# A change to a kernel

A Trainium2 kernel in raw Bass. Each change is traced through the code before it is run; then its result is given, and at the end why.

## The inputs

From the reference program:

~~~python
kernel_name = 'mk_xattn_ffn_d1_seqx_r4_0f6130'
~~~

The reference program's inputs, by name, type and shape:

~~~text
x: float32 [64, 128, 256]
ctx_768: float32 [64, 128, 192]
mask_BxS2_bk0: bool [64, 128]
L0_xattn_ln_x_g: float32 [192]
L0_xattn_ln_x_b: float32 [192]
L0_xattn_ln_l_g: float32 [256]
L0_xattn_ln_l_b: float32 [256]
L0_xattn_qn_g: float32 [64]
L0_xattn_kn_g: float32 [64]
L0_xattn_Wq: float32 [256, 256]
L0_xattn_Wkv: float32 [512, 192]
L0_xattn_Wlkv: float32 [512, 256]
L0_xattn_Wo: float32 [256, 256]
L0_xattn_bo: float32 [256]
L0_ffn_router_weight: float32 [32, 256]
L0_ffn_router_bias: float32 [32]
L0_ffn_gate_w: float32 [32, 128, 256]
L0_ffn_up_w: float32 [32, 128, 256]
L0_ffn_down_w: float32 [32, 256, 128]
L0_ffn_shared_gate_w: float32 [256, 256]
L0_ffn_shared_up_w: float32 [256, 256]
L0_ffn_shared_down_w: float32 [256, 256]
~~~

## The kernel

This version passes the check below. Parts that the changes do not touch are left out, as marked.

~~~python
import concourse.bass as bass
from concourse import mybir
from contextlib import ExitStack
P = 128
NB, D, DC = 64, 256, 192
H, DH = 4, 64
E, I, TOPK, NG = 32, 128, 4, 4
UNITS = NB // 2
T = NB * P
ROW = D + 2
TILES = (T * TOPK + E * (P - 1)) // P
SLOTS = 8
TILES = -(-TILES // SLOTS) * SLOTS
FILL = 4
NPT = -(-TILES // P)
KC = DC - P
LN_EPS, RMS_EPS = 1e-5, 1e-8
SCALE, ROUTE_SCALE = DH ** -0.5, 2.5
NEG = 1e30
BIG = 3e38
NOWHERE = T * TOPK + 7
class Unit:
    def __init__(self, i, par):
        self.i, self.par = i, par
        self.n = 2 * i + par
    def __add__(self, d):
        q, r = divmod(self.par + d, 2)
        return Unit(self.i + q, r)
    def exists(self):
        return 0 <= self.n < UNITS
def ge(eng, sem, value):
    if value > 0:
        eng.wait_ge(sem, value)
def upto(value, cap):
    return min(value, cap)
def at(start, n):
    return slice(start, start + n) if isinstance(start, int) else bass.ds(start, n)
def in_order(step, n):
    for s in range(n):
        step(Unit(s // 2, s % 2))
RSQRT_STEPS = 8
N_LINKS = 3 + RSQRT_STEPS
G_LINKS, R_LINKS = 8, 13
B_LINKS, A_LINKS, S_LINKS = 4, 7, 10
BLANK_UNIT = 16 * 2 * TOPK // FILL
CONSTS = 26
MADE = 16
DESTS = 16
EARLY = 7
IN_ARENA = 4
ER_DEPTH = 4
def build(nc, x, ctx, mask, ln_x_g, ln_x_b, ln_l_g, ln_l_b, qn_g, kn_g, wq, wkv, wlkv, wo, bo,
          rw, rb, gate, up, down, sgate, sup, sdown, out):
    fp32, bf16, i32, u8 = mybir.dt.float32, mybir.dt.bfloat16, mybir.dt.int32, mybir.dt.uint8
    ALU, ACT, AX = mybir.AluOpType, mybir.ActivationFunctionType, mybir.AxisListType.X
    lists = nc.dram_tensor("lists", [TILES * P, ROW], fp32).ap()
    expert_out = nc.dram_tensor("expert_out", [T * TOPK, D], fp32).ap()
    with ExitStack() as c:
        def sb(name, shape, dt=fp32):
            return c.enter_context(nc.sbuf_tensor(name, shape, dt))
        def pb(name, shape):
            return c.enter_context(nc.psum_tensor(name, shape, fp32))
        def sem(name):
            return c.enter_context(nc.semaphore(name))
# ... lines 65 to 72 left out
        def part(*shape):
            n = 1
            for s in shape:
                n *= s
            v = arena[:, used[0]:used[0] + n]
            used[0] += n
            if len(shape) == 1:
                return v
            names = "abcd"[:len(shape)]
            return v.rearrange(f"p ({' '.join(names)}) -> p {' '.join(names)}",
                               **dict(zip(names, shape)))
# ... lines 84 to 91 left out
        sq = part(2, 3 * D)
        raw = part(2, 3 * D)
        qT = part(2, 2, 2, P)
        kT = part(4, 2, 2 * P)
        probs = part(2, H, 2 * P)
        probsT = part(2, 2, H * P)
        oT = part(D)
        vv = part(4 * 2, H, DH)
        spare = used[0]
        pay_mid = part(2, TOPK, ROW)
        late = 2 * E + 2 * 2 * P + 2 * TOPK * E + 2 * TOPK * ROW
        assert used[0] <= E * 3 * D - late, (used[0], E * 3 * D - late)
        used[0] = E * 3 * D - late
        w_r = part(2, E)
        n1T = part(2, 2 * P)
        wj = part(2, TOPK, E)
        pay_last = part(2, TOPK, ROW)
        early = E - -(-late // D)
        w_gu = arena[:, 0:E * 2 * D].rearrange("p (e k n) -> p e k n", e=E, k=2)
        w_dn = arena[:, E * 2 * D:E * 3 * D].rearrange("p (e n) -> p e n", e=E)
        pay = sb("pay", [P, 4, TOPK, ROW])
        mask_u8 = sb("mask_u8", [1, 4, 2, P], u8)
        mask_row = sb("mask_row", [1, 2, 2, P], bf16)
        ones_row = sb("ones_row", [1, P], bf16)
        ones_sq = sb("ones_sq", [P, P], bf16)
        tri = sb("tri", [P, P], bf16)
        gl, bl = sb("gl", [P, 2]), sb("bl", [P, 2])
        gx, bx = sb("gx", [P, 3]), sb("bx", [P, 3])
        gqk = sb("gqk", [P, 3])
        bo_b = sb("bo_b", [P, D])
        rb_b = sb("rb_b", [P, 1, E])
        stats = sb("stats", [P, 6, 6])
        mv = sb("mv", [P, 6, 2])
        va, ra, nb = sb("va", [P, 30]), sb("ra", [P, 30]), sb("nb", [P, 6])
        ry, rt = sb("ry", [P, 30]), sb("rt", [P, 30])
        nmax = sb("nmax", [P, 2, H])
        den, rden = sb("den", [P, 2, H]), sb("rden", [P, 2, H])
        esc = sb("esc", [P, 2, E])
        sc = sb("sc", [P, 2, E])
        sfc = sb("sfc", [P, 2, E])
        g8 = sb("g8", [P, 2, NG, 8])
        gs = sb("gs", [P, 2, 10])
        gr = sb("gr", [P, 2, 10])
        m8 = sb("m8", [P, 2, 8])
        gm = sb("gm", [P, 2, NG])
# ... lines 137 to 142 left out
        before = sb("before", [P, 2, E], bf16)
# ... lines 144 to 175 left out
        made = sem("made")
        shared_in = sem("shared_in")
        gains = sem("gains")
        loaded = [sem("loaded0"), sem("loaded1")]
        mask_ready = sem("mask_ready")
        hats, xhat = sem("hats"), sem("xhat")
# ... lines 182 to 200 left out
        biased = sem("biased")
# ... lines 202 to 208 left out
        rows = pay.rearrange("p a k n -> p (a k) n")
# ... lines 210 to 231 left out
        def scaling(j):
            heads = raw[:, j, :].rearrange("p (g d) -> p g d", d=DH)
            return (heads, heads,
                    ra[:, 6 + 12 * j:18 + 12 * j].rearrange("p (g o) -> p g o", o=1).to_broadcast([P, 12, DH]))
        def paid(u):
            if u.n == UNITS - 1:
                return pay_last
            return pay_mid if u.n % 3 == 1 else pay[:, 0:2] if u.n % 3 == 0 else pay[:, 2:4]
        def slots(u):
            return slot[:, 3 if u.n == UNITS - 1 else u.n % 3]
        def n1_bank(u):
            return ps[2] if (u + 2).exists() else ps[0]
        def rank_bank(u):
            return ps[0] if (u + 3).exists() else ps[4]
        def scattered(b, units):
            return 16 * 2 * TOPK * len(range(b, units, 3))
        def arrived(t):
            return 16 * (t // SLOTS + 1)
        def left(t):
            return 16 * (t // SLOTS)
        def rsqrt(link, y, v, g, t):
            link(nc.vector.tensor_scalar(g.bitcast(i32), v.bitcast(i32), -0.5, float(0x5f3759df), ALU.mult, ALU.add))
            link(nc.vector.tensor_tensor(t, g, g, ALU.mult))
            link(nc.vector.tensor_tensor(t, t, v, ALU.mult))
            link(nc.vector.scalar_tensor_tensor(t, t, -10.0 / 3.0, t, ALU.add, ALU.mult))
            link(nc.vector.scalar_tensor_tensor(g, t, 5.0, g, ALU.add, ALU.mult))
            link(nc.vector.scalar_tensor_tensor(t, g, -27.0 / 1024.0, g, ALU.mult, ALU.mult))
            link(nc.vector.tensor_tensor(t, t, v, ALU.mult))
            link(nc.vector.scalar_tensor_tensor(y, t, 9.0 / 16.0, g, ALU.add, ALU.mult))
        def col(v, a, b):
            return v[a:b].rearrange("(p o) -> p o", o=1)
        def wide(v):
            return v.rearrange("(a n) -> a n", a=1).to_broadcast([P, v.shape[0]])
        er = arena[:, 0:ER_DEPTH * 2 * TOPK * D].rearrange("p (a j k n) -> p a j k n", a=ER_DEPTH, j=2, k=TOPK)
        used[0] = ER_DEPTH * 2 * TOPK * D
        esum, e2 = part(2, D), part(2, 2, D)
        res = part(2, 2, D)
        late_set = [part(2 * D) for _ in range(4)]
        early_set = [arena[:, spare + n * 2 * D:spare + (n + 1) * 2 * D] for n in range(3)] + [flat_p[:, 0:2 * D]]
        flat_y = pay[:, 2:4].rearrange("p a k n -> p (a k n)")
        mid_set = [flat_y[:, n * 2 * D:(n + 1) * 2 * D] for n in range(4)]
        assert spare + 3 * 2 * D <= E * 3 * D - late
        def shared_set(u):
            return early_set if u < IN_ARENA else mid_set if u < EARLY else late_set
        def n1_of(u):
            return shared_set(u)[0].rearrange("p (j n) -> p j n", j=2)
        def n1T_of(u):
            return shared_set(u)[1].rearrange("p (k n) -> p k n", k=2)
        def gated(u):
            return shared_set(u)[2 + u % 2].rearrange("p (m n) -> p m n", m=2)
        @block.sync
        def _(sp):
            def load(u):
                ge(sp, hats, u.n - 1)
                ge(sp, mask_ready, u.n - 3)
                sp.dma_start(x1[:, at(2 * u.n, 2), :],
                             x[at(2 * u.n, 2)].rearrange("j p n -> p j n")).then_inc(loaded[u.par], 16)
                sp.dma_start(c_in[:, u.par], ctx[at(2 * u.n, 2)].rearrange("j p n -> p j n"))\
                  .then_inc(loaded[u.par], 16)
                sp.dma_start(mask_u8[0:1, u.n % 4], mask[0:1, at(2 * u.n, 2), :])\
                  .then_inc(loaded[u.par], 16)
            load(Unit(0, 0))
            for dst, src in (
                (w_lat[:, :, 0:D], wq.rearrange("(k p) n -> p k n", p=P)),
                (w_lat[:, :, D:3 * D], wlkv.rearrange("(k p) n -> p k n", p=P)),
                (w_ctx[:, 0, :], wkv[0:P, :]), (w_ctx[:, 1, :], wkv[KC:DC, :]),
                (w_ctx[0:KC, 2, :], wkv[P:DC, :]), (w_ctx[KC:P, 2, :], wkv[0:KC, :]),
                (w_o, wo.rearrange("(k p) n -> p k n", p=P)),
                (w_r, rw.rearrange("(k p) n -> p k n", p=P)),
                (gl[:, 0:1], col(ln_l_g, 0, P)), (gl[:, 1:2], col(ln_l_g, P, D)),
                (bl[:, 0:1], col(ln_l_b, 0, P)), (bl[:, 1:2], col(ln_l_b, P, D)),
                (gx[:, 0:1], col(ln_x_g, 0, P)), (gx[:, 1:2], col(ln_x_g, KC, DC)),
                (gx[0:KC, 2:3], col(ln_x_g, P, DC)), (gx[KC:P, 2:3], col(ln_x_g, 0, KC)),
                (bx[:, 0:1], col(ln_x_b, 0, P)), (bx[:, 1:2], col(ln_x_b, KC, DC)),
                (bx[0:KC, 2:3], col(ln_x_b, P, DC)), (bx[KC:P, 2:3], col(ln_x_b, 0, KC)),
                (gqk[0:DH, 1:2], col(qn_g, 0, DH)), (gqk[DH:P, 1:2], col(qn_g, 0, DH)),
                (gqk[0:DH, 2:3], col(kn_g, 0, DH)), (gqk[DH:P, 2:3], col(kn_g, 0, DH)),
                (bo_b[:, :], wide(bo)), (rb_b[:, 0, :], wide(rb)),
            ):
                sp.dma_start(dst, src).then_inc(consts, 16)
            load(Unit(0, 1))
            for dst, src in ((w_sg, sgate), (w_su, sup), (w_sd, sdown)):
                sp.dma_start(dst[:, :, :], src.rearrange("(k p) n -> p k n", p=P)).then_inc(shared_in, 16)
            def blank_pages(at_page, n, signal):
                for m in range(0, n, FILL):
                    sp.dma_start(lists[at((at_page + m) * P, FILL * P), :].rearrange("(p k) n -> p k n", p=P),
                                 pad[:, :, :]).then_inc(signal, 16)
            def blank_unit(u):
                ge(sp, blank[u.par], BLANK_UNIT * u.i)
                blank_pages(2 * TOPK * u.n + E, 2 * TOPK, blank[u.par])
            def spread_rows(u):
                sp.wait_ge(pay_x, 2 * u.n + 2)
                ge(sp, spread[u.par], 32 * u.i)
                for j in range(2):
                    sp.dma_start(paid(u)[:, j, 1:TOPK, 0:D],
                                 paid(u)[:, j, 0:1, 0:D].to_broadcast([P, TOPK - 1, D])).then_inc(spread[u.par], 16)
            def step(s):
                if (s + 3).exists():
                    load(s + 3)
                if s.exists():
                    blank_unit(s)
                if (s + -2).exists() and s.exists():
                    spread_rows(s + -2)
            sp.wait_ge(made, MADE)
            load(Unit(1, 0))
            blank_pages(0, E, blank_start)
# ... lines 338 to 349 left out
            def load_tile(t, n):
                ge(sp, xst_full, t - SLOTS + 1)
                ge(sp, dest_kept, t - SLOTS + 1)
                sp.dma_start(xs[n], lists[at(t * P, P), :]).then_inc(xs_in[n], 16)
            for t in range(TILES):
                load_tile(t, t % SLOTS)
# ... lines 356 to 360 left out
            er_d = expert_out.rearrange("(b p k) n -> p b k n", p=P, k=TOPK)
            out_d = out.rearrange("b p n -> p b n")
            def load_er(v):
                ge(sp, dC, v - ER_DEPTH + 1)
                sp.dma_start(er[:, v % ER_DEPTH], er_d[:, at(2 * v, 2)]).then_inc(er_in[v % ER_DEPTH], 16)
            def store(v):
                sp.wait_ge(res_done, v + 1)
                sp.dma_start(out_d[:, at(2 * v, 2), :], res[:, v % 2]).then_inc(stored[v % 2], 16)
            for v in range(ER_DEPTH):
                load_er(v)
            for v in range(UNITS):
                if v + ER_DEPTH < UNITS:
                    load_er(v + ER_DEPTH)
                store(v)
            for m in stored:
                sp.wait_ge(m, 16 * UNITS // 2)
        @block.gpsimd
        def _(pool):
            pool.memset(ident[:, :], 0.0).then_inc(q3, 1)
            pool.memset(tri[:, :], 0.0).then_inc(q3, 1)
            pool.memset(ones_sq[:, :], 1.0).then_inc(made, 1)
            pool.memset(ones_row[:, :], 1.0).then_inc(made, 1)
            pool.memset(ones_e[:, :], 1.0).then_inc(made, 1)
            pool.memset(va[:, :], 1.0).then_inc(made, 1)
            pool.memset(before[:, :, :], 0.0).then_inc(made, 1)
            pool.memset(gs[:, :, :], BIG).then_inc(made, 1)
            pool.memset(t36[:, :, :], BIG).then_inc(made, 1)
            pool.memset(pad[:, :, 0:D + 1], 0.0).then_inc(made, 1)
            pool.memset(pad[:, :, D + 1:ROW].bitcast(i32), NOWHERE).then_inc(made, 1)
            pool.memset(kept[:, :, :], 0.0).then_inc(made, 1)
            pool.memset(off[:, :, :], 0.0).then_inc(made, 1)
            pool.memset(given[:, :, :], 0.0).then_inc(made, 1)
            pool.iota(first[:, :], pattern=[[P * P, NPT]], base=0, channel_multiplier=P,
                      allow_small_or_imprecise_dtypes=True).then_inc(made, 1)
            pool.iota(place[:, :, :], pattern=[[P * TOPK, 2], [1, TOPK]], base=0,
                      channel_multiplier=TOPK).then_inc(made, 1)
            pool.wait_ge(q3, 2)
            pool.affine_select(out=ident[:, :], in_=ident[:, :], compare_op=ALU.not_equal, fill=1.0,
                               base=0, pattern=[[-1, P]], channel_multiplier=1).then_inc(made, 1)
            pool.affine_select(out=tri[:, :], in_=tri[:, :], compare_op=ALU.is_ge, fill=1.0,
                               base=0, pattern=[[-1, P]], channel_multiplier=1).then_inc(made, 1)
            pool.wait_ge(made, MADE)
            def mask_bias(u):
                ge(pool, loaded[u.par], 48 * (u.i + 1))
                ge(pool, s_full, 2 * (u.n - 1))
                pool.tensor_scalar(mask_row[0:1, u.par], mask_u8[0:1, u.n % 4],
                                   NEG, -NEG, ALU.mult, ALU.add).then_inc(mask_ready, 1)
            def add_bias(u):
                ge(pool, xhat, u.n + 1)
                ge(pool, s_full, 2 * u.n - 1)
                xu = x1[:, at(2 * u.n, 2), :]
                pool.tensor_tensor(xu, xu, bo_b[:, :].rearrange("p (o n) -> p o n", o=1).to_broadcast([P, 2, D]),
                                   ALU.add).then_inc(biased, 1)
            def places(u):
                ge(pool, pay_x, 2 * u.n + 2)
                pool.tensor_scalar(paid(u)[:, :, :, D + 1:ROW].bitcast(i32),
                                   place[:, :, :].rearrange("p j (k o) -> p j k o", o=1),
                                   float(u.n * 2 * P * TOPK), None, ALU.add).then_inc(placed, 1)
            def scatter_row(u, j, k):
                pool.indirect_dma_start(
                    lists, bass.IndirectOffsetOnAxis(ap=slots(u)[:, j, k:k + 1], axis=0),
                    paid(u)[:, j, k, :], None).then_inc(scat[u.n % 3], 16)
            def scatter_first(u):
                ge(pool, placed, u.n + 1)
                if (u + 2).exists():
                    pool.wait_ge(spread[u.par], 32 * (u.i + 1))
                ge(pool, rows_ready, u.n + 1)
                if u.n == 0:
# ... lines 429 to 452 left out
            def step(s):
                a, r = s + 1, s + -3
                if a.exists():
                    add_bias(a)
                    mask_bias(a)
                if (s + -4).exists():
                    scatter_second(s + -4)
                if r.exists():
                    places(r)
                    scatter_first(r)
# ... lines 463 to 466 left out
            def scatter_tile(t, n):
                pool.wait_ge(dest_kept, t + 1)
                pool.wait_ge(yy_done, t + 1)
                pool.indirect_dma_start(
                    expert_out, bass.IndirectOffsetOnAxis(ap=dest[:, t % DESTS, 1:2], axis=0),
                    yy[n], None, bounds_check=T * TOPK - 1, oob_is_err=False).then_inc(y_out[n], 16)
            for t in range(TILES):
                scatter_tile(t, t % SLOTS)
        @block.tensor
        def _(pe):
            pe.wait_ge(consts, 16 * CONSTS)
            pe.wait_ge(made, MADE)
            def turn_x(u):
                pe.wait_ge(xhat, u.n + 1)
                ge(pe, pc_free, 2 * u.n - 1)
                for j in range(2):
                    for k in range(2):
                        m = pe.transpose(ps[2][:, k * D + j * P:k * D + (j + 1) * P],
                                         x_hat[:, j, k * P:(k + 1) * P], ident[:, :])
                m.then_inc(t_x, 1)
            def turn_c(u):
                pe.wait_ge(hats, u.n + 1)
                ge(pe, pa_free, 2 * u.n)
                hat = c_hat.rearrange("p j n -> p (j n)")
                for q in range(3):
                    m = pe.transpose(ps[0][:, q * P:(q + 1) * P], hat[:, q * P:(q + 1) * P], ident[:, :])
                m.then_inc(t_c, 1)
            def turn_n1(u):
                pe.wait_ge(pay_x, 2 * u.n + 2)
                pe.wait_ge(e_q, upto(u.n + 3, UNITS))
                ge(pe, e_n, u.n)
                ge(pe, ranks_read, u.n - 1)
                bank = n1_bank(u)
                for j in range(2):
                    for k in range(2):
                        m = pe.transpose(bank[:, k * D + j * P:k * D + (j + 1) * P],
                                         paid(u)[:, j, 0, k * P:(k + 1) * P], ident[:, :])
                m.then_inc(t_n, 1)
            def project_q(u, j):
# ... lines 506 to 510 left out
                else:
                    pe.wait_ge(pa_free, 2 * u.n + 1)
                tok = slice(j * P, (j + 1) * P)
                for k in range(2):
                    m = pe.matmul(ps[0][:, :], lnT[:, k, tok], w_lat[:, k, 0:2 * D], start=k == 0, stop=k == 1)
                m.then_inc(pa_full, 1)
            def project_kv(u):
                pe.wait_ge(e_c, u.n + 1)
                ge(pe, e_q, u.n)
                ge(pe, y_done, 2 * u.n - 2)
                ge(pe, lg_exp, u.n - 2)
                for j in range(2):
                    pe.matmul(ps[2 - j][:, :], cT[:, 2 * j, :], w_ctx[:, j, :], start=True, stop=False)
                for j in range(2):
                    rows = slice(j * KC, (j + 1) * KC)
                    m = pe.matmul(ps[2 - j][:, :], cT[rows, 1, :], w_ctx[rows, 2, :], start=False, stop=True)
                m.then_inc(pb_full, 2)
            def project_v(u, j):
                pe.wait_ge(pb_free, 2 * u.n + j + 1)
                tok = slice(j * P, (j + 1) * P)
                for k in range(2):
                    m = pe.matmul(ps[2 - j][:, 0:D], lnT[:, k, tok], w_lat[:, k, 2 * D:3 * D],
                                  start=k == 0, stop=k == 1)
                m.then_inc(pc_full, 1)
            def turn_k(u, j):
                pe.wait_ge(scaled[j], u.n + 1)
                if j == 0:
                    pe.wait_ge(pc_free, 2 * u.n + 1)
                    pe.wait_ge(e_x, upto(u.n + 2, UNITS))
                else:
                    pe.wait_ge(e_c, upto(u.n + 2, UNITS))
                bank = ps[2 - 2 * j]
                for k in range(2):
                    pe.transpose(bank[:, k * D:k * D + P], raw[:, j, 2 * D + k * P:2 * D + (k + 1) * P], ident[:, :])
                    m = pe.transpose(bank[:, k * D + P:(k + 1) * D], raw[:, j, D + k * P:D + (k + 1) * P], ident[:, :])
                m.then_inc(t_k, 1)
            def turn_q(u):
                pe.wait_ge(scaled[1], u.n + 1)
                pe.wait_ge(e_k, 2 * u.n + 1)
                for k in range(2):
                    for j in range(2):
                        m = pe.transpose(ps[2][:, k * D + j * P:k * D + (j + 1) * P],
                                         raw[:, j, k * P:(k + 1) * P], ident[:, :])
                m.then_inc(t_q, 1)
            def scores(u, j):
                b = 2 * u.n + j
                pe.wait_ge(mask_ready, u.n + 1)
                pe.wait_ge(e_q, u.n + 1)
                pe.wait_ge(e_k, b + 1)
                ge(pe, pt_ev, b - 1)
                bank = score_banks[j]
                for ch in range(2):
                    for r in range(2):
                        rows = slice(r * DH, (r + 1) * DH)
                        pe.matmul(bank[:, r, ch], qT[rows, u.par, ch, j, :],
                                  kT[rows, 2 * u.par + j, ch, :], start=True, stop=False)
                    for r in range(2):
                        m = pe.matmul(bank[:, r, ch, 0:P], ones_row[:, :], mask_row[0:1, u.par, j],
                                      start=False, stop=True)
                m.then_inc(s_full, 1)
            def turn_probs(u, j):
                b = 2 * u.n + j
                pe.wait_ge(exp_done, b + 1)
                for key in range(2):
                    for g in range(H):
                        m = pe.transpose(score_banks[j][:, key].rearrange("p a n -> p (a n)")[:, g * P:(g + 1) * P],
                                         probs[:, j, g, key * P:(key + 1) * P], ident[:, :])
                m.then_inc(pt_full, 1)
            def mix_values(u, j):
                b = 2 * u.n + j
                pe.wait_ge(pt_ev, b + 1)
                pe.wait_ge(pc_free, 2 * u.n + 2)
                ge(pe, ot_ev, b)
                for ch in range(2):
                    for key in range(2):
                        for r in range(2):
                            g, h = 2 * r + ch, 2 * ch + r
                            m = pe.matmul(psO[r * DH:(r + 1) * DH, ch * P:(ch + 1) * P],
                                          vv[:, 4 * u.par + 2 * j + key, h, :], probsT[:, j, key, g * P:(g + 1) * P],
                                          start=key == 0, stop=key == 1)
                m.then_inc(pv_full, 1)
            def out_proj(u, j):
                b = 2 * u.n + j
                pe.wait_ge(ot_ev, b + 1)
                if j == 0:
                    pe.wait_ge(pc_free, upto(2 * u.n + 4, NB))
                ge(pe, y_done, b)
                for k in range(2):
                    m = pe.matmul(ps[1][:, 0:D], oT[:, k * P:(k + 1) * P], w_o[:, k, :], start=k == 0, stop=k == 1)
                m.then_inc(y_full, 1)
            def logits_at(u):
                return ps[2][:, 0:2 * E] if (u + 2).exists() else ps[4][:, D:D + 2 * E]
            def logits(u):
                pe.wait_ge(e_n, u.n + 1)
                if not (u + 2).exists():
                    pe.wait_ge(ranks_read, u.n)
                for j in range(2):
                    for k in range(2):
                        m = pe.matmul(logits_at(u)[:, j * E:(j + 1) * E], n1T[:, k, j * P:(j + 1) * P], w_r[:, k, :],
                                      start=k == 0, stop=k == 1)
                m.then_inc(lg_full, 1)
            def positions(u):
# ... lines 613 to 615 left out
                pe.wait_ge(e_k, upto(2 * u.n + 8, NB))
                bank = rank_bank(u)
                for j in range(2):
                    o = bank[:, D + (2 + j) * E:D + (3 + j) * E]
                    pe.matmul(o, tri[:, :], chosen[:, u.par, j, :], start=True, stop=False)
                    if j == 1:
                        pe.matmul(o, ones_sq[:, :], chosen[:, u.par, 0, :], start=False, stop=False)
                    pe.matmul(o, ones_sq[:, :], before[:, u.par, :], start=False, stop=True)
                pe.matmul(bank[:, D + 4 * E:D + 5 * E], ones_sq[:, :], before[:, 1 - u.par, :],
                          start=True, stop=True).then_inc(pos_full, 1)
            def step(s):
                a, cc, r = s + 1, s + -2, s + -3
# ... lines 628 to 671 left out
            def shared_turn(u):
                pe.wait_ge(nh, u + 1)
                ge(pe, nt_ev, u)
                for j in range(2):
                    for k in range(2):
                        m = pe.transpose(psO[:, k * D + j * P:k * D + (j + 1) * P],
                                         n1_of(u)[:, j, k * P:(k + 1) * P], ident[:, :])
                m.then_inc(nt_full, 1)
            def shared_up(u, mm):
                pe.wait_ge(nt_ev, u + 1)
                if u == 0:
                    pe.wait_ge(lg_exp, UNITS - 2)
                ge(pe, sh_done, 2 * u - 1 + mm)
                for which, w in ((0, w_sg), (1, w_su)):
                    for k in range(2):
                        m = pe.matmul(ps[2 + mm][:, which * D:(which + 1) * D], w[:, k, mm * P:(mm + 1) * P],
                                      n1T_of(u)[:, k, :], start=k == 0, stop=k == 1)
                m.then_inc(sgu_full, 1)
            def shared_down(u):
                pe.wait_ge(sh_done, 2 * u + 2)
                for j in range(2):
                    ge(pe, sx_done, 2 * u + j - 1)
                    for mm in range(2):
                        m = pe.matmul(dbank[j][:, 0:D], gated(u)[:, mm, j * P:(j + 1) * P], w_sd[:, mm, :],
                                      start=mm == 0, stop=mm == 1)
                    m.then_inc(sd_full, 1)
            def table_as_row():
                pe.wait_ge(table_made, 1)
                for q in range(NPT):
                    m = pe.matmul(ps[4][0:1, q * P:(q + 1) * P], tab_f[:, q:q + 1], ident[:, :], start=True, stop=True)
                m.then_inc(table_row, 1)
# ... lines 703 to 734 left out
            def turn_x(t, n):
                pe.wait_ge(xs_in[n], arrived(t))
                ge(pe, xst_ev, t - 1)
                for k in range(2):
                    m = pe.transpose(ps[n % 2][:, k * P:(k + 1) * P], xs[n][:, k * P:(k + 1) * P], ident[:, :])
                m.then_inc(xst_full, 1)
            def gate_up(t, n):
                pe.wait_ge(xst_ev, t + 1)
                pe.wait_ge(w_ready, t + 1)
                ge(pe, hh_done, t - 1)
                for which in range(2):
                    for k in range(2):
                        m = pe.matmul(ps[2 + n % 2][:, which * P:(which + 1) * P],
                                      w_now[n % 2][:, k, which * I:(which + 1) * I],
                                      xsT[:, n % 2, k * P:(k + 1) * P], start=k == 0, stop=k == 1)
                m.then_inc(gu_full, 1)
            def down_proj(t, n, e):
                pe.wait_ge(hh_done, t + 1)
                if t == 0:
                    pe.wait_ge(weights_l, 16)
                ge(pe, yy_done, t - 1)
                pe.matmul(dbank[n % 2][:, 0:D], hh[:, n % 4, :],
                          w_dn[:, at(e, 1), :].rearrange("p a n -> p (a n)"), start=True, stop=True)\
                  .then_inc(dn_full, 1)
            expert_regs = [pe.alloc_register(f"expert{d}") for d in range(4)]
            expert = {}
            def read_expert(t):
                reg = expert_regs[t % 4]
                pe.load(reg, tab[0:1, t:t + 1])
                expert[t] = pe.snap(reg, min_val=0, max_val=E - 1)
# ... lines 765 to 786 left out
        def _(act):
            act.wait_ge(made, MADE)
            def normalise_x(u):
                act.wait_ge(dN, N_LINKS * (u.n + 1))
                ge(act, t_x, u.n)
                for j in range(2):
                    a = act.activation(x_hat[:, j, :], x1[:, at(2 * u.n + j, 1), :].rearrange("p a n -> p (a n)"),
                                       ACT.Identity, bias=nb[:, j:j + 1], scale=ra[:, j:j + 1])
                a.then_inc(xhat, 1)
            def normalise_c(u):
                ge(act, t_c, u.n)
                for j in range(2):
                    a = act.activation(c_hat[:, j, :], c_in[:, u.par, j, :],
                                       ACT.Identity, bias=nb[:, 2 + j:3 + j], scale=ra[:, 2 + j:3 + j])
                a.then_inc(hats, 1)
            def rows_to_scatter(u, j):
                if j == 0:
                    act.wait_ge(dN, N_LINKS * (u.n + 5))
                    if u.n != UNITS - 1:
                        ge(act, scat[u.n % 3], scattered(u.n % 3, u.n))
                many = 1 if (u + 2).exists() else TOPK
                act.activation(paid(u)[:, j, 0:many, 0:D], x1[:, at(2 * u.n + j, 1), :].to_broadcast([P, many, D]),
                               ACT.Identity, bias=nb[:, 4 + j:5 + j], scale=ra[:, 4 + j:5 + j]).then_inc(pay_x, 1)
            def inputs_x(u):
                act.wait_ge(t_x, u.n + 1)
                ge(act, pc_full, 2 * u.n)
                for k in range(2):
                    a = act.activation(lnT[:, k, :], ps[2][:, k * D:(k + 1) * D], ACT.Identity,
                                       bias=bl[:, k:k + 1], scale=gl[:, k:k + 1])
                a.then_inc(e_x, 1)
            def inputs_c(u):
                act.wait_ge(t_c, u.n + 1)
                ge(act, pb_full, 2 * u.n)
                for q, g in ((0, 0), (1, 2), (2, 1)):
                    a = act.activation(cT[:, q, :], ps[0][:, q * P:(q + 1) * P], ACT.Identity,
                                       bias=bx[:, g:g + 1], scale=gx[:, g:g + 1])
                a.then_inc(e_c, 1)
            def projected_q(u, j):
                b = 2 * u.n + j
                act.wait_ge(pa_full, b + 1)
                ge(act, ss_done, b - 1)
                a = act.activation(sq[:, j, 0:2 * D], ps[0][:, :], ACT.Square)
                if j == 1:
                    a.then_inc(sq_full, 1)
                ge(act, t_q, u.n)
                act.activation(raw[:, j, 0:2 * D], ps[0][:, :], ACT.Copy).then_inc(pa_free, 1)
            def projected_kv(u, j):
# ... lines 834 to 843 left out
                act.activation(vv[:, 4 * u.par + 2 * j, :, 0:DH],
                               bank[:, D:2 * D].rearrange("p (h d) -> p h d", d=DH), ACT.Copy).then_inc(pb_free, 1)
            def values_copy(u, j):
                b = 2 * u.n + j
                act.wait_ge(pc_full, b + 1)
                act.activation(vv[:, 4 * u.par + 2 * j + 1, :, 0:DH],
                               ps[2 - j][:, 0:D].rearrange("p (h d) -> p h d", d=DH), ACT.Copy).then_inc(pc_free, 1)
            def exps(u, j):
                b = 2 * u.n + j
                act.wait_ge(m_done, b + 1)
                ge(act, pt_full, b - 1)
                for g in range(H):
                    a = act.activation(probs[:, j, g, :], score_banks[j][:, g // 2, g % 2], ACT.Exp,
                                       bias=nmax[:, j, g:g + 1], accum_out=den[:, j, g:g + 1])
                a.then_inc(den_done, 1)
            def weigh_probs(u, j):
                b = 2 * u.n + j
                act.wait_ge(rden_done, b + 1)
                for g in range(H):
                    a = act.activation(probs[:, j, g, :], probs[:, j, g, :], ACT.Copy, scale=rden[:, j, g:g + 1])
                a.then_inc(exp_done, 1)
            def probs_copy(u, j):
                b = 2 * u.n + j
                act.wait_ge(pt_full, b + 1)
                ge(act, pv_full, b - 1)
                for key in range(2):
                    a = act.activation(probsT[:, j, key, :], score_banks[j][:, key].rearrange("p a n -> p (a n)"), ACT.Copy)
                a.then_inc(pt_ev, 1)
            def o_copy(u, j):
                b = 2 * u.n + j
                act.wait_ge(pv_full, b + 1)
                ge(act, y_full, b)
                act.activation(oT, psO[:, 0:D], ACT.Copy).then_inc(ot_ev, 1)
            def n1_copy(u):
                act.wait_ge(t_n, u.n + 1)
                ge(act, lg_full, u.n)
                act.activation(n1T.rearrange("p k n -> p (k n)"), n1_bank(u)[:, :], ACT.Copy).then_inc(e_n, 1)
            def logit_exp(u):
                act.wait_ge(lg_full, u.n + 1)
                ge(act, ch_done, u.n)
                act.activation(esc[:, :, :].rearrange("p j e -> p (j e)"),
                               ps[2][:, 0:2 * E] if (u + 2).exists() else ps[4][:, D:D + 2 * E], ACT.Exp,
                               scale=-1.0).then_inc(lg_exp, 1)
            def k_copy(u, j):
                act.wait_ge(t_k, 2 * u.n + j + 1)
                ge(act, s_full, 2 * (u.n - 2) + j + 1)
                act.activation(kT[:, 2 * u.par + j].rearrange("p k n -> p (k n)"), ps[2 - 2 * j][:, :], ACT.Copy)\
                   .then_inc(e_k, 1)
            def q_copy(u):
                act.wait_ge(t_q, u.n + 1)
                act.activation(qT[:, u.par].rearrange("p k j n -> p (k j n)"), ps[2][:, :], ACT.Copy,
                               scale=gqk[:, 0:1]).then_inc(e_q, 1)
# ... lines 896 to 956 left out
            def norm_again(u):
                ge(act, nt_full, u)
                for j in range(2):
                    b = 2 * u + j
                    a = act.activation(n1_of(u)[:, j, :], x1[:, b, :], ACT.Identity,
                                       bias=mr[:, b, 0:1], scale=mr[:, b, 1:2])
                a.then_inc(nh, 1)
            def turned(u):
                act.wait_ge(nt_full, u + 1)
                ge(act, sgu_full, 2 * u)
                act.activation(shared_set(u)[1], psO[:, :], ACT.Copy).then_inc(nt_ev, 1)
            def shared_silu(u, mm):
                act.wait_ge(sgu_full, 2 * u + mm + 1)
                ge(act, sd_full, 2 * (u - 1))
                act.activation(gated(u)[:, mm, :], ps[2 + mm][:, 0:D], ACT.Silu).then_inc(ssg_done, 1)
# ... lines 972 to 1001 left out
            def rows_copy(t, n):
                act.wait_ge(xst_full, t + 1)
                ge(act, gu_full, t - 1)
                act.activation(xsT[:, n % 2, :], ps[n % 2][:, 0:D], ACT.Copy).then_inc(xst_ev, 1)
            def weights_copy(t, n, e):
                ge(act, gu_full, t - 1)
                act.activation(w_now[n % 2], w_gu[:, at(e, 1)].rearrange("p a k n -> p (a k) n"), ACT.Copy)\
                   .then_inc(w_ready, 1)
            def gate_silu(t, n):
                act.wait_ge(gu_full, t + 1)
                ge(act, hh_done, t - 3)
                act.activation(sg[:, n % 4, :], ps[2 + n % 2][:, 0:P], ACT.Silu).then_inc(sg_done, 1)
            expert_regs = [act.alloc_register(f"next_expert{d}") for d in range(4)]
            expert = {}
            def read_expert(t):
                reg = expert_regs[t % 4]
                act.load(reg, tab[0:1, t:t + 1])
                expert[t] = act.snap(reg, min_val=0, max_val=E - 1)
# ... lines 1020 to 1037 left out
                shared_silu(u, 0)
                if u + 1 < UNITS:
                    turned(u + 1)
                shared_silu(u, 1)
        @block.vector
        def _(dve):
            dve.wait_ge(made, MADE)
            def chain(order, per_unit, u, meanwhile=None):
                n = [0]
                def link(ins):
                    n[0] += 1
                    ins.then_inc(order, 1)
                    if meanwhile:
                        meanwhile(n[0])
                    ge(dve, order, per_unit * u.n + n[0])
                return link, n
            def parts_of(run):
                return run.exists(), (run + -4).exists()
            def input_part(run, q):
                j = q // 2
                if q == 0:
                    ge(dve, loaded[run.par], 48 * (run.i + 1))
                if q % 2 == 0:
                    dve.bn_stats(stats[:, j, :], x1[:, at(2 * run.n + j, 1), :].rearrange("p a n -> p (a n)"))
                else:
                    m = dve.bn_stats(stats[:, 2 + j, :], c_in[:, run.par, j, :])
                    if j == 1:
                        m.then_inc(dI, 1)
            def input_statistics(run):
                for q in range(4):
                    input_part(run, q)
            def x1_statistics(u, j):
                dve.wait_ge(y_done, 2 * u.n + j + 1)
                dve.bn_stats(stats[:, 4 + j, :], x1[:, at(2 * u.n + j, 1), :].rearrange("p a n -> p (a n)"))\
                   .then_inc(dX, 1)
            def gather(run):
                new, old = parts_of(run)
                if new:
                    ge(dve, dI, run.n + 1)
                if old:
                    ge(dve, dX, 2 * (run.n - 4) + 2)
                for j in range(0 if new else 4, 6 if old else 4):
                    m = dve.bn_aggr(mv[:, j, :], stats[:, j, :])
                m.then_inc(dN, 1)
            def square_sums(u, j):
                b = 2 * u.n + j
                dve.wait_ge(sq_full, b + 1)
                dve.tensor_reduce(va[:, 6 + 12 * j:18 + 12 * j],
                                  sq[:, j, :].rearrange("p (g d) -> p g d", d=DH), AX, ALU.add).then_inc(ss_done, 1)
            def norms(run, meanwhile=None):
                link, n = chain(dN, N_LINKS, run, meanwhile)
                n[0] = 1
                ge(dve, dN, N_LINKS * run.n + 1)
                new, old = parts_of(run)
                heads = run + -2
                if new:
                    dve.tensor_scalar(va[:, 0:2], mv[:, 0:2, 1], 1.0 + LN_EPS, LN_EPS * LN_EPS, ALU.mult, ALU.add)
                lo, hi = 2 if new else 4, 6 if old else 4
                if hi > lo:
                    m = dve.tensor_scalar(va[:, lo:hi], mv[:, lo:hi, 1], LN_EPS, None, ALU.add)
                if heads.exists():
                    dve.wait_ge(ss_done, 2 * heads.n + 2)
                    v = va[:, 6:30]
                    m = dve.tensor_scalar(v, v, 1.0 / DH, RMS_EPS * RMS_EPS, ALU.mult, ALU.max)
                link(m)
                lo = 0 if new else 4
                top = 30 if heads.exists() else hi
                ge(dve, hats, upto(run.n, UNITS))
                ge(dve, pay_x, 2 * (run.n - 4))
                rsqrt(link, ra[:, lo:top], va[:, lo:top], ry[:, lo:top], rt[:, lo:top])
                if old:
                    u = run + -4
                    dve.scalar_tensor_tensor(mr[:, at(2 * u.n, 2), 0], mv[:, 4:6, 0], -1.0, ra[:, 4:6], ALU.mult, ALU.mult)
                    dve.tensor_copy(mr[:, at(2 * u.n, 2), 1:2], ra[:, 4:6].rearrange("p (j o) -> p j o", o=1))
                link(dve.scalar_tensor_tensor(nb[:, lo:hi], mv[:, lo:hi, 0], -1.0, ra[:, lo:hi], ALU.mult, ALU.mult))
                assert n[0] == N_LINKS
            def scale_heads(u, j):
                dve.wait_ge(pb_free, 2 * u.n + j + 1)
                dve.wait_ge(pa_free, 2 * u.n + j + 1)
                dve.tensor_tensor(*scaling(j), ALU.mult).then_inc(scaled[j], 1)
            def maxima(u, j):
                b = 2 * u.n + j
                dve.wait_ge(s_full, b + 1)
                ge(dve, exp_done, b - 1)
                dve.tensor_reduce(nmax[:, j, :], score_banks[j][:, :, :, :].rearrange("p r k n -> p (r k) n"), AX, ALU.max,
                                  negate=True).then_inc(m_done, 1)
            def invert_sums(u, j):
                b = 2 * u.n + j
                dve.wait_ge(den_done, b + 1)
                dve.reciprocal(rden[:, j, :], den[:, j, :]).then_inc(rden_done, 1)
            def residual(u, j):
                b = 2 * u.n + j
                dve.wait_ge(y_full, b + 1)
                dve.wait_ge(biased, u.n + 1)
                xb = x1[:, at(b, 1), :].rearrange("p a n -> p (a n)")
                dve.tensor_tensor(xb, xb, ps[1][:, 0:D], ALU.add).then_inc(y_done, 1)
            def top_scores(u, meanwhile=None):
                link, n = chain(dR, R_LINKS, u, meanwhile)
                dve.wait_ge(lg_exp, u.n + 1)
                link(dve.tensor_scalar(esc[:, :, :], esc[:, :, :], 1.0, None, ALU.add))
                link(dve.reciprocal(sc[:, :, :], esc[:, :, :]))
                link(dve.tensor_tensor(sfc[:, :, :], sc[:, :, :], rb_b[:, :, :].to_broadcast([P, 2, E]), ALU.add))
                for j in range(2):
                    for g in range(NG):
                        m = dve.max(g8[:, j, g, :], sfc[:, j, 8 * g:8 * g + 8])
                link(m)
            def best_groups(u, meanwhile=None):
                link, n = chain(dR, R_LINKS, u, meanwhile)
                n[0] = G_LINKS // 2
                link(dve.tensor_tensor(gs[:, :, 0:NG], g8[:, :, :, 0], g8[:, :, :, 1], ALU.add))
                for j in range(2):
                    m = dve.max(m8[:, j, :], gs[:, j, :])
                link(m)
                for j in range(2):
                    m = dve.match_replace(gr[:, j, :], m8[:, j, :], gs[:, j, :], -BIG)
                link(m)
                link(dve.tensor_tensor(gm[:, :, :], gr[:, :, 0:NG], gs[:, :, 0:NG], ALU.not_equal))
# ... lines 1155 to 1180 left out
            def read_ranks(u):
                dve.wait_ge(pos_full, u.n + 1)
                bank = rank_bank(u)
                rank = bank[:, D + 2 * E:D + 4 * E].rearrange("p (j e) -> p j e", j=2)
                both = [P, 2, E]
                dve.tensor_tensor(later[:, :, :], rank, kept[:, :, :].to_broadcast(both), ALU.is_ge)
                dve.scalar_tensor_tensor(code[:, :, :], rank, 1.0, off[:, :, :].to_broadcast(both), ALU.add, ALU.add)
                dve.tensor_scalar(need_i[:, :], bank[:, D + 4 * E:D + 5 * E], float(P - 1), None, ALU.add)\
                   .then_inc(ranks_read, 1)
# ... lines 1190 to 1217 left out
            def code_part(u, q):
                if q == 0:
                    dve.tensor_tensor(code2[:, :, :], code[:, :, :], chosen[:, u.par], ALU.mult).then_inc(dS, 1)
                else:
                    dve.wait_ge(dS, S_LINKS * u.n + A_LINKS + 1)
                    for j in range(2):
                        m = dve.max(c8[:, j, :], code2[:, j, :])
                    m.then_inc(dS, 1)
            def find_codes(u):
                code_part(u, 0)
                code_part(u, 1)
                dve.wait_ge(dS, S_LINKS * u.n + A_LINKS + 2)
            def weigh_slot(u, q):
                j, k = q // TOPK, q % TOPK
                m = dve.scalar_tensor_tensor(wj[:, j, k, :], code2[:, j, :], c8[:, j, k:k + 1], wts[:, j, :],
                                             ALU.is_equal, ALU.mult, accum_out=paid(u)[:, j, k, D:D + 1])
                if q == 2 * TOPK - 1:
                    m.then_inc(dS, 1)
            def give_slots(u):
                dve.wait_ge(dS, S_LINKS * (u.n + 1))
                dve.tensor_scalar(slots(u), c8[:, :, 0:TOPK], -1.0, None, ALU.add).then_inc(rows_ready, 1)
            def find_slots(u):
                assign_rest(u)
                find_codes(u)
                for q in range(2 * TOPK):
                    weigh_slot(u, q)
                give_slots(u)
# ... lines 1245 to 1247 left out
                def between_needs(n):
                    if n == 1:
                        residual(prev, 1)
                    if n == 3:
                        x1_statistics(prev, 1)
                def between_moves(n):
                    if n == B_LINKS + 1:
                        gather(run)
                def between_scores(n):
                    if r.exists() and n == 1:
                        code_part(r, 0)
                    if r.exists() and n == 3:
                        code_part(r, 1)
                def between_roots(n):
                    if r.exists() and n == 1:
                        dve.wait_ge(dS, S_LINKS * r.n + A_LINKS + 2)
                    if r.exists() and 2 <= n < 2 + 2 * TOPK:
                        weigh_slot(r, n - 2)
                def between_groups(n):
                    if n == G_LINKS // 2 + 1:
                        residual(s, 0)
                    if n == G_LINKS // 2 + 3:
                        x1_statistics(s, 0)
                def between_choices(n):
                    if ahead.exists() and G_LINKS < n <= G_LINKS + 4:
                        input_part(ahead, n - G_LINKS - 1)
# ... lines 1274 to 1310 left out
            dve.wait_ge(consts, 16 * CONSTS)
            dve.tensor_tensor(gqk[:, 0:1], gqk[:, 1:2], gqk[:, 2:3], ALU.mult).then_inc(gains, 1)
            dve.wait_ge(gains, 1)
            dve.tensor_scalar(gqk[:, 0:1], gqk[:, 0:1], SCALE, None, ALU.mult).then_inc(gains, 1)
            dve.wait_ge(gains, 2)
            input_statistics(Unit(0, 1))
# ... lines 1317 to 1327 left out
            def shared_hidden(u, mm):
                dve.wait_ge(ssg_done, 2 * u + mm + 1)
                g = gated(u)[:, mm, :]
                dve.tensor_tensor(g, g, ps[2 + mm][:, D:2 * D], ALU.mult).then_inc(sh_done, 1)
            dbank = [psS[:, 0].rearrange("p a n -> p (a n)"), psS[:, 1].rearrange("p a n -> p (a n)")]
            def add_shared(u):
                for j in range(2):
                    dve.wait_ge(sd_full, 2 * u + j + 1)
                    xb = x1[:, 2 * u + j, :]
                    dve.tensor_tensor(xb, xb, dbank[j][:, 0:D], ALU.add).then_inc(sx_done, 1)
            def shared_step(u):
                shared_hidden(u, 0)
                shared_hidden(u, 1)
                if u >= 1:
                    add_shared(u - 1)
# ... lines 1343 to 1384 left out
            def hidden(t, n):
                dve.wait_ge(sg_done, t + 1)
                ge(dve, dn_full, t - 3)
                dve.tensor_tensor(hh[:, n % 4, :], sg[:, n % 4, :], ps[2 + n % 2][:, P:2 * P], ALU.mult)\
                   .then_inc(hh_done, 1)
            def weigh_result(t, n):
                dve.wait_ge(dn_full, t + 1)
                dve.wait_ge(dest_kept, t + 1)
                ge(dve, y_out[n], left(t))
                dve.tensor_scalar(yy[n], dbank[n % 2][:, 0:D], dest[:, t % DESTS, 0:1].bitcast(fp32), None, ALU.mult)\
                   .then_inc(yy_done, 1)
            def keep_dest(t, n):
                dve.wait_ge(xs_in[n], arrived(t))
                ge(dve, y_out[n], left(t - (DESTS - SLOTS)))
                dve.tensor_copy(dest[:, t % DESTS, :], xs[n][:, D:ROW].bitcast(i32)).then_inc(dest_kept, 1)
# ... lines 1400 to 1408 left out
            def sum_rows(v):
                dve.wait_ge(er_in[v % ER_DEPTH], 16 * (v // ER_DEPTH + 1))
                four = er[:, v % ER_DEPTH]
                dve.tensor_tensor(e2, four[:, :, 0:2, :], four[:, :, 2:4, :], ALU.add).then_inc(dC, 1)
                dve.wait_ge(dC, v + 1)
                dve.tensor_tensor(esum, e2[:, :, 0, :], e2[:, :, 1, :], ALU.add).then_inc(dD, 1)
                dve.wait_ge(dD, v + 1)
                dve.wait_ge(sx_done, 2 * v + 2)
                ge(dve, stored[v % 2], 16 * (v // 2))
                dve.tensor_tensor(res[:, v % 2], esum, x1[:, at(2 * v, 2), :], ALU.add).then_inc(res_done, 1)
            summed = 0
            for u in range(EARLY, UNITS + 1):
# ... lines 1421 to 1429 left out
def kernel(x, ctx_768, mask_BxS2_bk0, L0_xattn_ln_x_g, L0_xattn_ln_x_b, L0_xattn_ln_l_g, L0_xattn_ln_l_b,
# ... lines 1431 to 1436 left out
    def by_chunk(w):
        return np.asarray(w).transpose(2, 0, 1).reshape(2, P, E, I).transpose(1, 0, 2, 3)
# ... lines 1439 to 1451 left out
    args = [nc.dram_tensor(f"in_{k}", v.shape, mybir.dt.from_np(v.dtype), kind="ExternalInput").ap()
            for k, v in arrays.items()]
    out = nc.dram_tensor("out_0", (NB, P, D), mybir.dt.float32, kind="ExternalOutput").ap()
# ... lines 1455 to 1459 left out
~~~

## The check

Each version is built for the chip and then run in the instruction-level simulator with its race detector on. The run must end, and the outputs must be finite and agree with the reference within bounds. A version can fail by a data race, a semaphore race, a deadlock, NaN or inf, wrong values, a read of memory that it has not written, or a refusal by the build. The simulator fills memory that was never written with NaN and refuses most reads of bytes that still belong to an earlier tile.

## Change 1, to the kernel above

~~~diff
--- before.py
+++ after.py
@@ -110,9 +110,8 @@
         w_gu = arena[:, 0:E * 2 * D].rearrange("p (e k n) -> p e k n", e=E, k=2)
         w_dn = arena[:, E * 2 * D:E * 3 * D].rearrange("p (e n) -> p e n", e=E)
         pay = sb("pay", [P, 4, TOPK, ROW])
-        mask_u8 = sb("mask_u8", [1, 4, 2, P], u8)
-        mask_row = sb("mask_row", [1, 2, 2, P], bf16)
-        ones_row = sb("ones_row", [1, P], bf16)
+        mask_u8 = sb("mask_u8", [DH + 1, 4, 2, P], u8)
+        mask_row = sb("mask_row", [DH + 1, 2, 2, 2 * P], bf16)
         ones_sq = sb("ones_sq", [P, P], bf16)
         tri = sb("tri", [P, P], bf16)
         gl, bl = sb("gl", [P, 2]), sb("bl", [P, 2])
@@ -288,7 +287,7 @@
                              x[at(2 * u.n, 2)].rearrange("j p n -> p j n")).then_inc(loaded[u.par], 16)
                 sp.dma_start(c_in[:, u.par], ctx[at(2 * u.n, 2)].rearrange("j p n -> p j n"))\
                   .then_inc(loaded[u.par], 16)
-                sp.dma_start(mask_u8[0:1, u.n % 4], mask[0:1, at(2 * u.n, 2), :])\
+                sp.dma_start(mask_u8[:, u.n % 4], mask[0:1, at(2 * u.n, 2), :].to_broadcast([DH + 1, 2, P]))\
                   .then_inc(loaded[u.par], 16)
             load(Unit(0, 0))
             for dst, src in (
@@ -379,7 +378,7 @@
             pool.memset(ident[:, :], 0.0).then_inc(q3, 1)
             pool.memset(tri[:, :], 0.0).then_inc(q3, 1)
             pool.memset(ones_sq[:, :], 1.0).then_inc(made, 1)
-            pool.memset(ones_row[:, :], 1.0).then_inc(made, 1)
+            pool.memset(mask_row[:, :, :, :], 0.0).then_inc(made, 1)
             pool.memset(ones_e[:, :], 1.0).then_inc(made, 1)
             pool.memset(va[:, :], 1.0).then_inc(made, 1)
             pool.memset(before[:, :, :], 0.0).then_inc(made, 1)
@@ -403,7 +402,7 @@
             def mask_bias(u):
                 ge(pool, loaded[u.par], 48 * (u.i + 1))
                 ge(pool, s_full, 2 * (u.n - 1))
-                pool.tensor_scalar(mask_row[0:1, u.par], mask_u8[0:1, u.n % 4],
+                pool.tensor_scalar(mask_row[:, u.par, :, 0:P], mask_u8[:, u.n % 4],
                                    NEG, -NEG, ALU.mult, ALU.add).then_inc(mask_ready, 1)
             def add_bias(u):
                 ge(pool, xhat, u.n + 1)
@@ -559,14 +558,15 @@
                 pe.wait_ge(e_k, b + 1)
                 ge(pe, pt_ev, b - 1)
                 bank = score_banks[j]
+                for r in range(2):
+                    row = slice(r * DH, r * DH + 1)
+                    pe.matmul(bank[:, r], ones_sq[row, :],
+                              mask_row[row, u.par, j:j + 1, :].to_broadcast([1, 2, 2 * P]), start=True, stop=False)
                 for ch in range(2):
                     for r in range(2):
                         rows = slice(r * DH, (r + 1) * DH)
-                        pe.matmul(bank[:, r, ch], qT[rows, u.par, ch, j, :],
-                                  kT[rows, 2 * u.par + j, ch, :], start=True, stop=False)
-                    for r in range(2):
-                        m = pe.matmul(bank[:, r, ch, 0:P], ones_row[:, :], mask_row[0:1, u.par, j],
-                                      start=False, stop=True)
+                        m = pe.matmul(bank[:, r, ch], qT[rows, u.par, ch, j, :],
+                                      kT[rows, 2 * u.par + j, ch, :], start=False, stop=ch == 1)
                 m.then_inc(s_full, 1)
             def turn_probs(u, j):
                 b = 2 * u.n + j
~~~

### Trace

1. The hunks, in order.
- Buffers: `mask_u8` goes from 1 partition to 65 (`DH + 1`). `mask_row` goes to 65 partitions and its last dim from P to 2P. `ones_row` goes.
- `load`: the mask DMA writes `mask_u8[:, u.n % 4]` from a source broadcast to `[DH + 1, 2, P]`; it still adds 16 to `loaded[u.par]`.
- Pool setup: the memset of `ones_row` becomes a memset of all of `mask_row` to 0, counted on `made`.
- `mask_bias`: reads 65 partitions and writes `mask_row[:, u.par, :, 0:P]`.
- `scores`: two K=1 matmuls with `start=True`, N=512, come first, one per `bank[:, r]`. Then four q·k matmuls with `start=False`. The four old mask matmuls go.

2. Space. `mask_u8` costs 4·2·128 = 1024 bytes per partition before and after, since a small tile reserves its bytes on all partitions. `mask_row` goes from 2·2·128·2 = 1024 to 2048 bytes. `ones_row` gives back 256. The net is +768 bytes. Several allocations are in omitted lines, so the total cannot be formed; the growth is small.

3. Does the mask DMA have legal, matching shapes? The source `mask[0:1, at(2 * u.n, 2), :]` is [1, 2, 128], broadcast on dim 0 to [65, 2, 128]. The destination `mask_u8[:, u.n % 4]` is [65, 2, 128]. Both sides are u8, so there is no cast, and SP may issue it. The broadcast repeats a source, while every destination byte is named once. For a slowest dim of 65, the largest divisor up to 16 is 13, so 13 engines carry data; the Trainium skill's page on DMA says the issuing sequencer then supplies the other 3 increments, and that only the full 16 means landed. The descriptors per engine are a handful. One DMA still totals 16, so a unit totals 48.

4. Is a partial count able to satisfy `ge(pool, loaded[u.par], 48 * (u.i + 1))`? For u=0 the wait is 48 on `loaded[0]`. `load(Unit(1, 0))`, n=2, adds to the same semaphore, but first waits `hats >= 1`. `hats` reaches 1 after `normalise_c` of unit 0. In `input_part`, DVE waits `loaded[0] >= 48` before the statistics that feed it, and `normalise_x` waits on `dN`. So all three DMAs of unit 0, the mask included, land before unit 2's first increment. In the middle, n=17 waits `hats >= 16`, covering unit 15 of its parity; the last, n=31, waits 30, covering unit 29. The slower 65-partition DMA changes nothing there.

5. Reuse of `mask_u8`. Unit 4 rewrites slot 0 after `ge(sp, mask_ready, u.n - 3)` = 1, which is `mask_bias` of unit 0 complete. Unit 31 rewrites slot 3 after `mask_ready >= 28`, unit 27's read. All 65 partitions are read by that one Pool instruction, whose increment fires on completion across the cores.

6. The count on `made`. The memsets counted are ones_sq, mask_row, ones_e, va, before, gs, t36, the two parts of pad, kept, off and given: 12. The two iotas make 14, the two `affine_select`s 16. `MADE` is 16, so neither a hang nor an early pass arises.

7. Who writes `mask_row[..., P:2P]`? Only `pool.memset(mask_row[:, :, :, :], 0.0)`, which covers both parities, both j and all 256 columns on partitions 0 to 64. Later `mask_bias` writes only `0:P`, so the zeros stay. Pool waits `made >= MADE` before its first `mask_bias`, which orders the memset and the overwrite even on different Q7 cores. PE waits `pe.wait_ge(made, MADE)` at the head of its block. No unwritten byte is read at partitions 0 and 64.

8. Legality of the Pool tensor_scalar. Output `mask_row[:, u.par, :, 0:P]` is [65, 2, 128] with row step 256; input is [65, 2, 128]. Both are SBUF, starting at partition 0. Values: mask 1 gives 1e30 − 1e30 = 0, mask 0 gives −1e30 in bf16.

9. Can Pool overwrite `mask_row` while PE reads it? `mask_bias(u)` waits `s_full >= 2 * (u.n - 1)`. For u=2 that is 2: both scores of unit 0. For u=31 it is 60: units 0 to 29. The mask matmuls now come before the one that increments; the Trainium skill's TensorE page states that matmuls start and complete in program order, so `s_full` covers their reads. In the other direction, `scores` waits `mask_ready >= u.n + 1` before the mask matmul.

10. Operand legality of the new matmul. `ones_sq[row, :]` is [1, 128] bf16 at partition 0 or 64, and ones everywhere. The moving operand `mask_row[row, u.par, j:j+1, :]` is [1, 1, 256] broadcast to [1, 2, 256] with a step of 0 in a free dim: 512 columns, the moving limit. Both operands share start partition 0 or 64, which are legal row starts. Output `bank[:, r]` is [128, 2, 256]. Is that one bank? `turn_probs` flattens `score_banks[j][:, key]` by "p a n" and places four 128-column blocks in it, so it holds 512 fp32 = 2 KiB. That a start of each is a bank boundary rests on `psS`, declared in omitted lines, but `dbank` takes equal 512-column pieces `psS[:, 0]` and `psS[:, 1]` of it.

11. Accumulation bits. For r=0 the mask matmul with `start=True` clears the bank's bits and writes all 512 columns over 128 partitions, setting every bit. Then ch=0 adds to columns 0:256 and ch=1 to 256:512, both `start=False`. No second `start=True` touches the bank before the read, so no partial sum is lost. Suspicion: `stop=ch == 1` leaves columns 0:256 without a closing matmul. The PSUM page gives `last_mm` the same behaviour as 0x0, so the data stands; whether the simulator polices it is not printed. In the removed code, too, no closing matmul covered columns P:2P of each [2P] group: its closing mask matmul covered only `0:P`.

12. Row tiles. Do two row tiles write one bank at once? For r=0 the mask uses row 0 and q·k uses rows 0 to 63; for r=1, row 64 and rows 64 to 127. Each bank gets writers sharing a row group, and the two tiles that may run side by side write different banks. The removed code sent row 0 into bank r=1 after rows 64 to 127.

13. Reuse of the PSUM bank. `ge(pe, pt_ev, b - 1)` precedes the mask matmuls: for b=2 it is 1, so `probs_copy` of block 0 is done with bank j=0; for b=63 it is 62, block 61, j=1. `probs_copy` follows `exps` and `maxima` of that block, so all engine readers of it are past.

14. Values. A column holds mask bias + q·k, with the bias in `0:P` of each ch, the context keys placed by `turn_k` in `k * D : k * D + P`, and 0 in the latent half. Both r and both ch get the same bias, as before. Adding q·k to −1e30 gives −1e30 in either order; adding to 0 is exact.

15. Remaining uses of `ones_row`: among the printed lines only `scores` read it, and that read is gone. Omitted lines cannot be judged.

16. Weighing. No fault was found. The riskiest access is the read of `mask_row[64:65, ..., P:2P]`, closed by the full memset counted in `made` and by PE's wait for 16. The residue of doubt lies in omitted uses of `ones_row` and the closing flag. The forecast is a pass.

Verdict before the run: it passes the check (chance of passing: 87 in 100).

### Result

The version passed the check. It also gave the right result on a Trainium2 chip.

## Why change 1 passed

A near version failed with a data race:

~~~text
RaceCondition: Serialization hazard (Pool instruction with Q7 core 0 reading SBUF partitions 64-79 then Pool instruction with Q7 core 4 reading SBUF partitions 64-79): the earlier instruction is Pool instruction #25 and engine Pool is only synchronized with Pool instructions through #23 when the current instruction issues; two Q7 cores both reading, or both writing, the same 16 SBUF partitions at the same time can corrupt data and hang the Pool engine (seen on trn2 hardware). Make the Pool engine wait for the earlier instruction's completion before it issues the current one.
Earlier instruction:
[cut]
~~~

From that version to this one:

~~~diff
--- before.py
+++ after.py
@@ -283,12 +283,11 @@
             def load(u):
                 ge(sp, hats, u.n - 1)
-                ge(sp, mask_ready, 2 * (u.n - 3))
+                ge(sp, mask_ready, u.n - 3)
                 sp.dma_start(x1[:, at(2 * u.n, 2), :],
                              x[at(2 * u.n, 2)].rearrange("j p n -> p j n")).then_inc(loaded[u.par], 16)
                 sp.dma_start(c_in[:, u.par], ctx[at(2 * u.n, 2)].rearrange("j p n -> p j n"))\
                   .then_inc(loaded[u.par], 16)
-                for row in (0, DH):
-                    sp.dma_start(mask_u8[row:row + 1, u.n % 4], mask[0:1, at(2 * u.n, 2), :])\
-                      .then_inc(loaded[u.par], 16)
+                sp.dma_start(mask_u8[:, u.n % 4], mask[0:1, at(2 * u.n, 2), :].to_broadcast([DH + 1, 2, P]))\
+                  .then_inc(loaded[u.par], 16)
             load(Unit(0, 0))
             for dst, src in (
@@ -402,9 +401,8 @@
             pool.wait_ge(made, MADE)
             def mask_bias(u):
-                ge(pool, loaded[u.par], 64 * (u.i + 1))
+                ge(pool, loaded[u.par], 48 * (u.i + 1))
                 ge(pool, s_full, 2 * (u.n - 1))
-                for row in (0, DH):
-                    pool.tensor_scalar(mask_row[row:row + 1, u.par, :, 0:P], mask_u8[row:row + 1, u.n % 4],
-                                       NEG, -NEG, ALU.mult, ALU.add).then_inc(mask_ready, 1)
+                pool.tensor_scalar(mask_row[:, u.par, :, 0:P], mask_u8[:, u.n % 4],
+                                   NEG, -NEG, ALU.mult, ALU.add).then_inc(mask_ready, 1)
             def add_bias(u):
                 ge(pool, xhat, u.n + 1)
@@ -556,5 +554,5 @@
             def scores(u, j):
                 b = 2 * u.n + j
-                pe.wait_ge(mask_ready, 2 * u.n + 2)
+                pe.wait_ge(mask_ready, u.n + 1)
                 pe.wait_ge(e_q, u.n + 1)
                 pe.wait_ge(e_k, b + 1)
@@ -1059,5 +1057,5 @@
                 j = q // 2
                 if q == 0:
-                    ge(dve, loaded[run.par], 64 * (run.i + 1))
+                    ge(dve, loaded[run.par], 48 * (run.i + 1))
                 if q % 2 == 0:
                     dve.bn_stats(stats[:, j, :], x1[:, at(2 * run.n + j, 1), :].rearrange("p a n -> p (a n)"))
~~~

The place where it could most easily have broken is the step that fills two mask rows, at partitions 0 and 64. The passing version does it in one Pool instruction per unit: `pool.tensor_scalar(mask_row[:, u.par, :, 0:P], mask_u8[:, u.n % 4], ...)`, starting at partition 0 over 65 partitions. Counted from start 0, cores 0 to 3 take 16 partitions each, and partition 64 falls to core 4 alone.

The near version used `for row in (0, DH)`: two instructions, the second starting at partition 64. Cores are counted from the operand's start, so there core 0 serves partition 64. The message names core 0 on partitions 64-79 in an earlier Pool instruction, then core 4 on the same partitions in a later one, with Pool synchronized only through #23 while the earlier is #25. The earlier is likely the `row = DH` `tensor_scalar`, the later a full-height Pool instruction starting at 0, such as `add_bias`; the cut message does not print the pair. By the message, Pool has not waited for the earlier one's completion when it issues the later. The rule comes from the message.

The other differing lines follow: one broadcast mask DMA returns the counts to 48 and one `mask_ready` per unit.

The new accumulation order holds because each bank's `start=True` matmul writes all 512 columns before that bank's two `start=False` ones.

The trace in hindsight. Steps 6, 7 and 11 closed real risks: the `made` count of 16, the zeros in `P:2P`, and one `start=True` per bank. The trace never tested the hazard that sank the near version: step 8 checked the Pool operand's start partition ("starting at partition 0") for legality only, and did not ask which core serves partition 64 beside the next Pool instruction. The result settles the simulator's side of the closing-flag doubt in step 11 and the omitted uses of `ones_row` in step 15; the chip run gave right values too. Step 10 leaned on the unprinted `psS` declaration, and step 2 could not form the space total.

To carry over. When a change makes a Pool compute instruction reach a partition such as 64, check the operand's start partition: a start at 64 puts core 0 on partitions that core 4 serves in Pool instructions starting at 0, and where both read, or both write, those partitions, it needs a wait or an explicit drain between them, while one span from 0 keeps the cores the same.
